# A change to a kernel

A Trainium2 kernel in raw Bass. Each change is traced through the code before it is run; then its result is given, and at the end why.

## The inputs

The reference program's inputs, by name, type and shape:

~~~text
x: float32 [128, 32, 512]
cond_128: float32 [128, 128]
L0_cond_W0: float32 [128, 128]
L0_cond_b0: float32 [128]
L0_cond_W1: float32 [128, 128]
L0_cond_b1: float32 [128]
L0_cond_W2: float32 [128, 8]
L0_cond_b2: float32 [8]
L0_cond_weight: float32 [8, 32, 32, 1]
L0_cond_bias_k: float32 [8, 32]
L0_ffn_W_base: float32 [512, 512]
L0_ffn_b_base: float32 [512]
L0_ffn_A_w: float32 [16, 512]
L0_ffn_B_w: float32 [512, 16]
L0_ffn_router_w: float32 [8, 512]
L0_ffn_cores: float32 [8, 16, 16]
~~~

## The kernel

This version passes the check below.

~~~python
from contextlib import ExitStack
import concourse.bass as bass
from concourse import mybir
F32 = mybir.dt.float32
F32R = mybir.dt.float32r
ALU = mybir.AluOpType
ACT = mybir.ActivationFunctionType
AX_X = mybir.AxisListType.X
P = 128
GROUP = 4
LAG = 2
def adaln_ffn(nc, x, cond, W0, b0, W1, b1, W2, b2, weight, bias_k, W_base, b_base, A_w, B_w,
              router_w, cores, out):
    BATCH, CH, D = x.shape
    KC = W2.shape[1]
    O = W_base.shape[0]
    E, R, _ = cores.shape
    SPT = P // CH
    TILES = BATCH * CH // P
    GROUPS = TILES // GROUP
    DC = D // P
    OH = O // 2
    SM = R + E
    SH = SM // 2
    HC = OH + SH
    SCALING = 2.0
    IH = CH // 2
    assert E * R == P and O % 2 == 0 and D % P == 0 and TILES % GROUP == 0
    MID_H, MID_L, MID_H2, BIAS = 0, 32, 64, 96
    NBIAS = 5
    x_t = x.rearrange("(g j s) c d -> g j (s c) d", j=GROUP, s=SPT)
    out_t = out.rearrange("(g j s) c d -> g j (s c) d", j=GROUP, s=SPT)
    with ExitStack() as ctx:
        def sb(name, shape, dt=F32):
            return ctx.enter_context(nc.sbuf_tensor(name, shape, dt))
        def ps(name, shape):
            return ctx.enter_context(nc.psum_tensor(name, shape, F32))
        def sem(name):
            return ctx.enter_context(nc.semaphore(name))
        aggw_dram = nc.dram_tensor("aggw_scratch", (BATCH, CH * CH), F32).ap()
        aggb_dram = nc.dram_tensor("aggb_scratch", (2, BATCH, CH), F32).ap()
        ident = sb("ident", [P, P])
        ones_r = sb("ones_r", [P, P], F32R)
        samemask = sb("samemask", [P, SPT])
        cond_sb = sb("cond_sb", [P, P])
        condT = sb("condT", [P, P])
        W0_sb = sb("W0_sb", [P, P])
        W1_sb = sb("W1_sb", [P, P])
        W2_sb = sb("W2_sb", [P, KC])
        b0_col = sb("b0_col", [P, 1])
        b1_col = sb("b1_col", [P, 1])
        b2_bc = sb("b2_bc", [P, KC])
        h1T = sb("h1T", [P, P])
        h2T = sb("h2T", [P, P])
        clog = sb("clog", [P, KC])
        cnmax = sb("cnmax", [P, 1])
        cexp = sb("cexp", [P, KC])
        csum = sb("csum", [P, 1])
        crinv = sb("crinv", [P, 1])
        att = sb("att", [P, KC])
        attT = sb("attT", [KC, P])
        kw = sb("kw", [KC, CH, CH])
        kb = sb("kb", [KC, SPT, CH])
        aggw_sb = sb("aggw_sb", [P, CH, CH])
        aggb_hl = sb("aggb_hl", [P, 2, CH], F32R)
        aggw_c = sb("aggw_c", [P, TILES, CH])
        aggb_col = sb("aggb_col", [P, TILES])
        bias_rows = sb("bias_rows", [P, TILES * P])
        Wb_sb = sb("Wb_sb", [P, O // P, D])
        ar_sb = sb("ar_sb", [SM, D])
        Bw_sb = sb("Bw_sb", [P, O // P, R])
        bb_row = sb("bb_row", [1, O])
        cores_sb = sb("cores_sb", [P, R])
        WT_h = sb("WT_h", [P, DC, 2, HC], F32R)
        WT_l = sb("WT_l", [P, DC, 2, HC], F32R)
        wsum_s = sb("wsum_s", [P, SM])
        row_src = sb("row_src", [1, NBIAS, O], F32R)
        core_h = sb("core_h", [P, BIAS], F32R)
        core_l = sb("core_l", [P, BIAS], F32R)
        tail_w = sb("tail_w", [P, O], F32R)
        x_sb = sb("x_sb", [P, GROUP, D])
        xres = sb("xres", [P, GROUP, D])
        xT_h = sb("xT_h", [P, 2, DC, P], F32R)
        xT_l = sb("xT_l", [P, 2, DC, P], F32R)
        u_h = sb("u_h", [P, GROUP, 2, HC], F32R)
        u_l = sb("u_l", [P, GROUP, 2, HC], F32R)
        ablk = sb("ablk", [P, SPT, CH])
        ablk_h = sb("ablk_h", [P, 2, SPT, CH], F32R)
        ablk_l = sb("ablk_l", [P, 2, SPT, CH], F32R)
        small = sb("small", [P, SM])
        nmax = sb("nmax", [P, 1])
        eprob = sb("eprob", [P, E])
        esum = sb("esum", [P, 1])
        rinv = sb("rinv", [P, 1])
        z = sb("z", [P, E, R])
        zT_h = sb("zT_h", [P, P], F32R)
        zT_l = sb("zT_l", [P, P], F32R)
        tail_s = sb("tail_s", [P, 2, P], F32R)
        out_sb = sb("out_sb", [P, GROUP, O])
        pm = [ps("pm0", [P, 2, 512]), ps("pm1", [P, 2, 512])]
        pu = [ps("pu0", [P, 512]), ps("pu1", [P, 512])]
        px = ps("px", [P, 512])
        pz = ps("pz", [P, 512])
        pzT = pz[:, 0:P]
        pmT = pz[0:BIAS, P:2 * P]
        ld_cond, ld_w0, ld_w1, ld_w2 = sem("ld_cond"), sem("ld_w0"), sem("ld_w1"), sem("ld_w2")
        ld_b01, ld_b2, ld_kw, ld_kb = sem("ld_b01"), sem("ld_b2"), sem("ld_kw"), sem("ld_kb")
        ld_wb, ld_ar, ld_bw, ld_bb = sem("ld_wb"), sem("ld_ar"), sem("ld_bw"), sem("ld_bb")
        ld_cores = sem("ld_cores")
        ld_x = [sem(f"ld_x{j}") for j in range(GROUP)]
        x_kept = [sem(f"x_kept{j}") for j in range(GROUP)]
        stored = [sem(f"stored{j}") for j in range(GROUP)]
        scratch_out, aggw_back, rows_back = sem("scratch_out"), sem("aggw_back"), sem("rows_back")
        tail_rows = sem("tail_rows")
        consts, ident_ok, rows_set = sem("consts"), sem("ident_ok"), sem("rows_set")
        condT_ps, condT_ok = sem("condT_ps"), sem("condT_ok")
        h1_ps, h1_ok, h2_ps, h2_ok = sem("h1_ps"), sem("h1_ok"), sem("h2_ps"), sem("h2_ok")
        clog_ps, clog_ok, cnmax_ok, cexp_ok = sem("clog_ps"), sem("clog_ok"), sem("cnmax_ok"), sem("cexp_ok")
        crinv_ok, att_ok, attT_ps, attT_ok = sem("crinv_ok"), sem("att_ok"), sem("attT_ps"), sem("attT_ok")
        aggw_ps, aggw_a, aggw_d = sem("aggw_ps"), sem("aggw_a"), sem("aggw_d")
        aggb_ps, aggb_hl_ok, aggb_col_ok = sem("aggb_ps"), sem("aggb_hl_ok"), sem("aggb_col_ok")
        arT_ps, arT_h_ok, arT_l_ok = sem("arT_ps"), sem("arT_h_ok"), sem("arT_l_ok")
        wT_ps, wT_h_ok, wT_l_ok = sem("wT_ps"), sem("wT_h_ok"), sem("wT_l_ok")
        wsum_ps, row_h_ok, row_l_ok, wsum_s_ok = sem("wsum_ps"), sem("row_h_ok"), sem("row_l_ok"), sem("wsum_s_ok")
        bwT_ps, bwT_h_ok, bwT_l_ok = sem("bwT_ps"), sem("bwT_h_ok"), sem("bwT_l_ok")
        core_h_ok, core_l_ok = sem("core_h_ok"), sem("core_l_ok")
        xT_ps, xT_h_ok, xT_l_ok = sem("xT_ps"), sem("xT_h_ok"), sem("xT_l_ok")
        u_ps = [sem("u_ps0"), sem("u_ps1")]
        u_h_ok = [sem("u_h_ok0"), sem("u_h_ok1")]
        u_l_ok = [sem("u_l_ok0"), sem("u_l_ok1")]
        small_ok, nmax_ok, eprob_ok, rinv_ok, z_ok = (
            sem("small_ok"), sem("nmax_ok"), sem("eprob_ok"), sem("rinv_ok"), sem("z_ok"))
        zT_ps, zT_h_ok, zT_l_ok = sem("zT_ps"), sem("zT_h_ok"), sem("zT_l_ok")
        mT_ps, mT_h_ok, mT_l_ok = sem("mT_ps"), sem("mT_h_ok"), sem("mT_l_ok")
        ablk_f_ok, ablk_h_ok, ablk_ok, brow_ok = (
            sem("ablk_f_ok"), sem("ablk_h_ok"), sem("ablk_ok"), sem("brow_ok"))
        mix_ps = [sem("mix_ps0"), sem("mix_ps1")]
        tail_ps = [sem("tail_ps0"), sem("tail_ps1")]
        final_ok = [sem("final_ok0"), sem("final_ok1")]
        block = ctx.enter_context(nc.Block())
        def tile_of(g, j):
            return g * GROUP + j
        def nth_of_parity(g, j):
            return g * (GROUP // 2) + j // 2
        def wait_past(eng, semaphore, n):
            if not (isinstance(n, int) and n <= 0):
                eng.wait_ge(semaphore, n)
        def back(g, j, n):
            return (g, j - n) if j >= n else (g - 1, j - n + GROUP)
        def ahead(g, j):
            return (g, j + 1) if j + 1 < GROUP else (g + 1, 0)
        def real(g, j):
            return not isinstance(g, int) or 0 <= tile_of(g, j) < TILES
        def first(g, j, t):
            return isinstance(g, int) and tile_of(g, j) == t
        def run(eng, step, before_loop=None):
            for j in range(GROUP):
                step(0, j)
                if before_loop:
                    before_loop(j)
            for j in range(GROUP):
                step(1, j)
            with eng.Fori(2, GROUPS - 1) as g:
                for j in range(GROUP):
                    step(g, j)
            for j in range(GROUP):
                step(GROUPS - 1, j)
            for j in range(LAG + 1):
                step(GROUPS, j)
        @block.sync
        def _(sp):
            sp.dma_start(cond_sb[:], cond).then_inc(ld_cond, 16)
            sp.dma_start(W0_sb[:], W0).then_inc(ld_w0, 16)
            sp.dma_start(W1_sb[:], W1).then_inc(ld_w1, 16)
            sp.dma_start(ar_sb[0:R, :], A_w).then_inc(ld_ar, 16)
            sp.dma_start(ar_sb[R:SM, :], router_w).then_inc(ld_ar, 16)
            sp.dma_start(Wb_sb[:, 2:4, :],
                         W_base[2 * P:4 * P, :].rearrange("(c p) d -> p c d", p=P)).then_inc(ld_wb, 16)
            for j in range(GROUP):
                sp.dma_start(x_sb[:, j, :], x_t[0, j]).then_inc(ld_x[j], 16)
            sp.dma_start(Bw_sb[:], B_w.rearrange("(c p) r -> p c r", p=P)).then_inc(ld_bw, 16)
            sp.dma_start(bb_row[:], b_base.unsqueeze(0)).then_inc(ld_bb, 16)
            sp.wait_ge(aggw_a, 1)
            sp.wait_ge(aggw_d, 1)
            sp.dma_start(aggw_dram, aggw_sb[:].rearrange("b i o -> b (i o)")).then_inc(scratch_out, 16)
            sp.wait_ge(aggb_hl_ok, 2)
            sp.dma_start(aggb_dram.rearrange("h b o -> b h o"), aggb_hl[:].bitcast(F32)).then_inc(scratch_out, 16)
            sp.wait_ge(scratch_out, 32)
            back_t = aggw_dram.rearrange("(t s) (i o) -> s i t o", s=SPT, i=CH)
            for s in range(SPT):
                sp.dma_start(aggw_c[s * CH:(s + 1) * CH, :, :], back_t[s]).then_inc(aggw_back, 16)
            sp.wait_ge(rows_set, 1)
            for r, part in enumerate((0, 0, 1)):
                sp.dma_start(bias_rows[BIAS + r:BIAS + r + 1, :],
                             aggb_dram[part:part + 1].rearrange("h b o -> h (b o)")).then_inc(rows_back, 16)
            def store(g, j):
                sp.wait_ge(final_ok[j % 2], nth_of_parity(g, j) + 1)
                sp.dma_start(out_t[g, j], out_sb[:, j, :]).then_inc(stored[j], 16)
            def keep_x(g, j):
                sp.wait_ge(ld_x[j], 16 * (g + 1))
                sp.dma_start(xres[:, j, :], x_sb[:, j, :]).then_inc(x_kept[j], 16)
            def next_x(g, j):
                sp.wait_ge(xT_ps, tile_of(g, j) + 1)
                sp.wait_ge(x_kept[j], 16 * (g + 1))
                sp.dma_start(x_sb[:, j, :], x_t[g + 1, j]).then_inc(ld_x[j], 16)
            def step(g, j):
                r = back(g, j, LAG + 1)
                if real(*r):
                    store(*r)
                if real(g, j):
                    keep_x(g, j)
                    if real(g + 1, j):
                        next_x(g, j)
            def bias_rows_of_tail(j):
                if j == 0:
                    sp.wait_ge(row_h_ok, 3)
                    sp.wait_ge(row_l_ok, 2)
                    for r in range(NBIAS):
                        sp.dma_start(tail_w[BIAS + r:BIAS + r + 1, :].bitcast(F32),
                                     row_src[0:1, r, :].bitcast(F32)).then_inc(tail_rows, 16)
            run(sp, step, bias_rows_of_tail)
            for j in range(GROUP):
                sp.wait_ge(stored[j], 16 * GROUPS)
        @block.gpsimd
        def _(pool):
            pool.memset(ident[:], 0.0).then_inc(ident_ok, 1)
            pool.wait_ge(ident_ok, 1)
            pool.affine_select(out=ident[:], in_=ident[:], compare_op=ALU.not_equal, fill=1.0, base=0,
                               pattern=[[-1, P]], channel_multiplier=1).then_inc(ident_ok, 1)
            pool.dma_start(b0_col[:], b0.unsqueeze(1)).then_inc(ld_b01, 16)
            pool.dma_start(b1_col[:], b1.unsqueeze(1)).then_inc(ld_b01, 16)
            pool.dma_start(W2_sb[:], W2).then_inc(ld_w2, 16)
            pool.dma_start(b2_bc[:], b2.unsqueeze(0).to_broadcast([P, KC])).then_inc(ld_b2, 16)
            pool.dma_start(kw[:], weight.rearrange("k o i one -> k o (i one)")).then_inc(ld_kw, 16)
            pool.dma_start(kb[:], bias_k.unsqueeze(1).to_broadcast([KC, SPT, CH])).then_inc(ld_kb, 16)
            pool.dma_start(cores_sb[:], cores.rearrange("e r q -> (e r) q")).then_inc(ld_cores, 16)
            pool.wait_ge(ident_ok, 2)
            pool.memset(bias_rows[BIAS:P, :], 1.0).then_inc(rows_set, 1)
            pool.wait_ge(rows_set, 1)
            pool.wait_ge(consts, 2 + SPT)
            pool.wait_ge(aggw_back, 16 * SPT)
            def mixing_matrix(g, j):
                m = tile_of(g, j)
                par = j % 2
                wait_past(pool, ablk_ok, m)
                wait_past(pool, brow_ok, m)
                wait_past(pool, mix_ps[par], nth_of_parity(g, j))
                aggw_t = aggw_c[:, bass.ds(m, 1), :].to_broadcast([P, SPT, CH])
                mask = samemask[:].unsqueeze(2).to_broadcast([P, SPT, CH])
                pool.tensor_tensor(ablk[:], aggw_t, mask, ALU.mult).then_inc(ablk_f_ok, 1)
                pool.tensor_tensor(ablk_h[:, par], aggw_t, mask, ALU.mult).then_inc(ablk_h_ok, 1)
                pool.wait_ge(ablk_f_ok, m + 1)
                pool.wait_ge(ablk_h_ok, m + 1)
                pool.tensor_tensor(ablk_l[:, par], ablk[:], ablk_h[:, par].bitcast(F32),
                                   ALU.subtract).then_inc(ablk_ok, 1)
                if first(g, j, 0):
                    pool.wait_ge(rows_back, 16 * 3)
                wait_past(pool, tail_ps[par], nth_of_parity(g, j))
                pool.wait_ge(ablk_ok, m + 1)
                pool.tensor_copy(tail_s[BIAS:P, par, :],
                                 bias_rows[BIAS:P, bass.ds(m * P, P)]).then_inc(brow_ok, 1)
            for j in range(GROUP):
                mixing_matrix(0, j)
            with pool.Fori(1, GROUPS) as g:
                for j in range(GROUP):
                    mixing_matrix(g, j)
        @block.tensor
        def _(pe):
            def transposes_x(g, j):
                t = tile_of(g, j)
                pe.wait_ge(ld_x[j], 16 * (g + 1))
                wait_past(pe, xT_l_ok, t)
                for k in range(DC):
                    last = pe.transpose(px[:, k * P:(k + 1) * P], x_sb[:, j, k * P:(k + 1) * P], ident[:])
                last.then_inc(xT_ps, 1)
            def product(g, j, half):
                t = tile_of(g, j)
                if half == 0:
                    pe.wait_ge(xT_l_ok, t + 1)
                wait_past(pe, u_l_ok[half], t)
                for k in range(DC):
                    if first(g, j, 0) and half == 0:
                        pe.wait_ge(wT_l_ok, k + 1)
                    for n, (s, w) in enumerate(((xT_h, WT_h), (xT_h, WT_l), (xT_l, WT_h))):
                        last = pe.matmul(pu[half][:, 0:HC], s[:, j % 2, k, :], w[:, k, half, :],
                                         start=(k == 0 and n == 0), stop=(k == DC - 1 and n == 2))
                last.then_inc(u_ps[half], 1)
            def mix(g, j):
                m = tile_of(g, j)
                par = j % 2
                pe.wait_ge(ablk_ok, m + 1)
                wait_past(pe, final_ok[par], nth_of_parity(g, j))
                for half in range(2):
                    pe.wait_ge(u_l_ok[half], m + 1)
                    for n, (s, w) in enumerate(((ablk_h, u_h), (ablk_h, u_l), (ablk_l, u_h))):
                        last = pe.matmul(pm[par][:, half, 0:HC], s[:, par].rearrange("p s o -> p (s o)"),
                                         w[:, j, half, :], start=(n == 0), stop=(n == 2))
                last.then_inc(mix_ps[par], 1)
            def z_transpose(g, j):
                m = tile_of(g, j)
                wait_past(pe, mT_l_ok, m)
                pe.wait_ge(z_ok, m + 1)
                pe.transpose(pzT, z[:].rearrange("p e r -> p (e r)"), ident[:]).then_inc(zT_ps, 1)
            def core_product(g, j):
                pe.wait_ge(zT_l_ok, tile_of(g, j) + 1)
                for n, (s, w) in enumerate(((core_h, zT_h), (core_h, zT_l), (core_l, zT_h))):
                    last = pe.matmul(pmT, s[:], w[:], start=(n == 0), stop=(n == 2))
                last.then_inc(mT_ps, 1)
            def tail(g, j):
                m = tile_of(g, j)
                par = j % 2
                pe.wait_ge(mT_l_ok, m + 1)
                pe.wait_ge(brow_ok, m + 1)
                for half in range(2):
                    last = pe.matmul(pm[par][:, half, 0:OH], tail_s[:, par, :],
                                     tail_w[:, half * OH:(half + 1) * OH],
                                     start=False, stop=True, skip_group_check=True)
                last.then_inc(tail_ps[par], 1)
            pe.wait_ge(ident_ok, 2)
            pe.wait_ge(ld_cond, 16)
            pe.transpose(pz[:, 0:P], cond_sb[:], ident[:]).then_inc(condT_ps, 1)
            pe.wait_ge(ld_w0, 16)
            pe.wait_ge(condT_ok, 1)
            pe.matmul(pz[:, P:2 * P], W0_sb[:], condT[:], start=True, stop=True).then_inc(h1_ps, 1)
            pe.wait_ge(ld_w1, 16)
            pe.wait_ge(h1_ok, 1)
            pe.matmul(pz[:, 0:P], W1_sb[:], h1T[:], start=True, stop=True).then_inc(h2_ps, 1)
            pe.wait_ge(ld_ar, 32)
            for k in range(DC):
                last = pe.transpose(px[:, k * SM:(k + 1) * SM], ar_sb[:, k * P:(k + 1) * P], ident[0:SM, 0:SM])
            last.then_inc(arT_ps, 1)
            pe.wait_ge(ld_w2, 16)
            pe.wait_ge(h2_ok, 1)
            pe.matmul(pz[:, P:P + KC], h2T[:], W2_sb[:], start=True, stop=True).then_inc(clog_ps, 1)
            pe.wait_ge(ld_wb, 32)
            def transposes_w(k):
                for c in range(O // P):
                    last = pe.transpose(pm[k // 2][:, k % 2, c * P:(c + 1) * P],
                                        Wb_sb[:, c, k * P:(k + 1) * P], ident[:])
                last.then_inc(wT_ps, 1)
            transposes_w(0)
            transposes_w(1)
            pe.wait_ge(att_ok, 1)
            pe.transpose(pz[0:KC, 0:P], att[:], ident[:]).then_inc(attT_ps, 1)
            transposes_w(2)
            pe.wait_ge(ld_kw, 16)
            pe.wait_ge(ld_kb, 16)
            pe.wait_ge(attT_ok, 1)
            for h in range(2):
                pe.matmul(pu[h][:], attT[:], kw[:, :, h * IH:(h + 1) * IH].rearrange("k o i -> k i o"),
                          start=True, stop=True).then_inc(aggw_ps, 1)
            pe.matmul(pz[:, 0:CH], attT[:], kb[:, 0, :], start=True, stop=True)
            pe.matmul(pz[:, P:2 * P], kb[:].rearrange("k s o -> k (s o)"), attT[:],
                      start=True, stop=True).then_inc(aggb_ps, 1)
            transposes_w(3)
            pe.wait_ge(arT_l_ok, 1)
            transposes_x(0, 0)
            pe.wait_ge(aggw_a, 1)
            pe.wait_ge(aggw_d, 1)
            def column_sums():
                pe.wait_ge(consts, 2)
                pe.wait_ge(wT_l_ok, DC)
                for half in range(2):
                    for k in range(DC):
                        for n, w in enumerate((WT_h, WT_l)):
                            last = pe.matmul(pm[0][:, half, 0:HC], ones_r[:], w[:, k, half, :],
                                             start=(k == 0 and n == 0), stop=(k == DC - 1 and n == 1))
                last.then_inc(wsum_ps, 1)
            def transposes_bw():
                pe.wait_ge(ld_bw, 16)
                for c in range(O // P):
                    last = pe.transpose(pm[1][0:R, 0, c * P:(c + 1) * P], Bw_sb[:, c, :], ident[:])
                last.then_inc(bwT_ps, 1)
            def step(g, j):
                m, r = back(g, j, LAG), back(g, j, LAG + 1)
                if first(g, j, LAG):
                    pe.wait_ge(wsum_s_ok, 1)
                    pe.wait_ge(row_l_ok, 1)
                if first(g, j, LAG + 1):
                    pe.wait_ge(bwT_l_ok, 1)
                    pe.wait_ge(tail_rows, 16 * NBIAS)
                if real(*m):
                    mix(*m)
                if real(*ahead(g, j)):
                    transposes_x(*ahead(g, j))
                if real(*r):
                    tail(*r)
                if real(g, j):
                    product(g, j, 0)
                if first(g, j, 0):
                    column_sums()
                    transposes_bw()
                if first(g, j, LAG):
                    pe.wait_ge(aggb_col_ok, SPT)
                    pe.wait_ge(core_l_ok, 1)
                if real(*m):
                    z_transpose(*m)
                if real(g, j):
                    product(g, j, 1)
                if real(*m):
                    core_product(*m)
            run(pe, step)
        @block.scalar
        def _(act):
            act.dma_start(Wb_sb[:, 0:2, :],
                          W_base[0:2 * P, :].rearrange("(c p) d -> p c d", p=P)).then_inc(ld_wb, 16)
            def high_xT(g, j):
                act.wait_ge(xT_ps, tile_of(g, j) + 1)
                act.activation(xT_h[:, j % 2].rearrange("p c t -> p (c t)"), px[:], ACT.Copy).then_inc(xT_h_ok, 1)
            def high_u(g, j, half):
                act.wait_ge(u_ps[half], tile_of(g, j) + 1)
                act.activation(u_h[:, j, half, :], pu[half][:, 0:HC], ACT.Copy).then_inc(u_h_ok[half], 1)
            def exps(g, j):
                act.wait_ge(nmax_ok, tile_of(g, j) + 1)
                act.activation(eprob[:], small[:, R:SM], ACT.Exp, bias=nmax[:, 0:1],
                               accum_out=esum[:, 0:1]).then_inc(eprob_ok, 1)
            def high_zT(g, j):
                act.wait_ge(zT_ps, tile_of(g, j) + 1)
                act.activation(zT_h[:], pzT, ACT.Copy).then_inc(zT_h_ok, 1)
            def high_mT(g, j):
                act.wait_ge(mT_ps, tile_of(g, j) + 1)
                act.activation(tail_s[0:BIAS, j % 2, :], pmT, ACT.Copy).then_inc(mT_h_ok, 1)
            def high_w(k):
                act.wait_ge(wT_ps, k + 1)
                act.activation(WT_h[:, k, :, 0:OH], pm[k // 2][:, k % 2, :].rearrange("p (h o) -> p h o", h=2),
                               ACT.Copy).then_inc(wT_h_ok, 1)
            act.wait_ge(ld_b01, 32)
            act.wait_ge(h1_ps, 1)
            act.activation(h1T[:], pz[:, P:2 * P], ACT.Gelu, bias=b0_col[:, 0:1]).then_inc(h1_ok, 1)
            act.wait_ge(h2_ps, 1)
            act.activation(h2T[:], pz[:, 0:P], ACT.Gelu, bias=b1_col[:, 0:1]).then_inc(h2_ok, 1)
            act.wait_ge(cnmax_ok, 1)
            act.activation(cexp[:], clog[:], ACT.Exp, bias=cnmax[:, 0:1], accum_out=csum[:, 0:1]).then_inc(cexp_ok, 1)
            act.wait_ge(arT_ps, 1)
            act.activation(WT_h[:, :, :, OH:HC],
                           px[:, 0:DC * SM].rearrange("p (c h s) -> p c h s", c=DC, h=2),
                           ACT.Copy).then_inc(arT_h_ok, 1)
            high_w(0)
            high_w(1)
            act.wait_ge(aggw_ps, 1)
            act.activation(aggw_sb[:, 0:IH, :].rearrange("b i o -> b (i o)"), pu[0][:], ACT.Copy).then_inc(aggw_a, 1)
            high_w(2)
            high_w(3)
            high_xT(0, 0)
            def biases():
                act.wait_ge(wsum_ps, 1)
                for r in range(0, 3, 2):
                    act.activation(row_src[0:1, r, :].rearrange("p (h o) -> p h o", h=2), pm[0][0:1, :, 0:OH],
                                   ACT.Copy).then_inc(row_h_ok, 1)
                act.wait_ge(ld_bb, 16)
                act.activation(row_src[0:1, 3, :], bb_row[:], ACT.Copy).then_inc(row_h_ok, 1)
            def low_rank_weights():
                act.wait_ge(bwT_ps, 1)
                act.wait_ge(consts, 2)
                for row in (MID_H, MID_L):
                    act.activation(tail_w[row:row + R, :], pm[1][0:R, 0, :], ACT.Copy,
                                   scale=SCALING).then_inc(bwT_h_ok, 1)
                act.wait_ge(ld_cores, 16)
                act.activation(core_h[:].rearrange("p (n c) -> p n c", n=3)[:, :, 0:R],
                               cores_sb[:].unsqueeze(1).to_broadcast([P, 3, R]), ACT.Copy).then_inc(core_h_ok, 1)
            def step(g, j):
                m, r = back(g, j, LAG), back(g, j, LAG + 1)
                if real(*r):
                    high_mT(*r)
                if real(*m):
                    exps(*m)
                if real(*ahead(g, j)):
                    high_xT(*ahead(g, j))
                if real(*m):
                    high_zT(*m)
                if real(g, j):
                    high_u(g, j, 0)
                if first(g, j, 0):
                    biases()
                if real(g, j):
                    high_u(g, j, 1)
                if first(g, j, 0):
                    low_rank_weights()
            run(act, step)
        @block.vector
        def _(dve):
            def low(out_, psum, high):
                return dve.tensor_tensor(out_, psum, high.bitcast(F32), ALU.subtract)
            def low_xT(g, j):
                dve.wait_ge(xT_h_ok, tile_of(g, j) + 1)
                low(xT_l[:, j % 2].rearrange("p c t -> p (c t)"), px[:],
                    xT_h[:, j % 2].rearrange("p c t -> p (c t)")).then_inc(xT_l_ok, 1)
            def low_u(g, j, half):
                dve.wait_ge(u_h_ok[half], tile_of(g, j) + 1)
                low(u_l[:, j, half, :], pu[half][:, 0:HC], u_h[:, j, half, :]).then_inc(u_l_ok[half], 1)
            def small_columns(g, j):
                m = tile_of(g, j)
                par = j % 2
                dve.wait_ge(mix_ps[par], nth_of_parity(g, j) + 1)
                wait_past(dve, z_ok, m)
                dve.scalar_tensor_tensor(out=small[:].rearrange("p (h s) -> p h s", h=2),
                                         in0=wsum_s[:].rearrange("p (h s) -> p h s", h=2),
                                         scalar=aggb_col[:, bass.ds(m, 1)],
                                         in1=pm[par][:, :, OH:HC],
                                         op0=ALU.mult, op1=ALU.add).then_inc(small_ok, 1)
                dve.wait_ge(small_ok, m + 1)
                dve.tensor_reduce(nmax[:], small[:, R:SM], AX_X, ALU.max, negate=True).then_inc(nmax_ok, 1)
            def routed(g, j):
                m = tile_of(g, j)
                dve.wait_ge(eprob_ok, m + 1)
                dve.reciprocal(rinv[:], esum[:]).then_inc(rinv_ok, 1)
                wait_past(dve, zT_ps, m)
                dve.wait_ge(rinv_ok, m + 1)
                dve.scalar_tensor_tensor(out=z[:], in0=small[:, 0:R].unsqueeze(1).to_broadcast([P, E, R]),
                                         scalar=rinv[:, 0:1], in1=eprob[:].unsqueeze(2).to_broadcast([P, E, R]),
                                         op0=ALU.mult, op1=ALU.mult).then_inc(z_ok, 1)
            def low_zT(g, j):
                dve.wait_ge(zT_h_ok, tile_of(g, j) + 1)
                low(zT_l[:], pzT, zT_h[:]).then_inc(zT_l_ok, 1)
            def low_mT(g, j):
                dve.wait_ge(mT_h_ok, tile_of(g, j) + 1)
                low(tail_s[MID_L:MID_L + R, j % 2, :], pz[MID_L:MID_L + R, P:2 * P],
                    tail_s[MID_L:MID_L + R, j % 2, :]).then_inc(mT_l_ok, 1)
            def final(g, j):
                par = j % 2
                dve.wait_ge(x_kept[j], 16 * (g + 1))
                wait_past(dve, stored[j], 16 * g)
                dve.wait_ge(tail_ps[par], nth_of_parity(g, j) + 1)
                dve.tensor_tensor(out_sb[:, j, :].rearrange("p (h o) -> p h o", h=2), pm[par][:, :, 0:OH],
                                  xres[:, j, :].rearrange("p (h o) -> p h o", h=2),
                                  ALU.add).then_inc(final_ok[par], 1)
            def low_w(k):
                dve.wait_ge(wT_h_ok, k + 1)
                low(WT_l[:, k, :, 0:OH], pm[k // 2][:, k % 2, :].rearrange("p (h o) -> p h o", h=2),
                    WT_h[:, k, :, 0:OH]).then_inc(wT_l_ok, 1)
            dve.memset(samemask[:], 0.0).then_inc(consts, 1)
            dve.memset(core_h[:].bitcast(F32), 0.0)
            dve.memset(core_l[:].bitcast(F32), 0.0)
            dve.memset(tail_w[:].bitcast(F32), 0.0)
            dve.memset(ones_r[:].bitcast(F32), 1.0).then_inc(consts, 1)
            dve.wait_ge(consts, 2)
            for s in range(SPT):
                dve.memset(samemask[s * CH:(s + 1) * CH, s:s + 1], 1.0).then_inc(consts, 1)
            dve.wait_ge(condT_ps, 1)
            dve.tensor_copy(condT[:], pz[:, 0:P]).then_inc(condT_ok, 1)
            dve.wait_ge(ld_b2, 16)
            dve.wait_ge(clog_ps, 1)
            dve.tensor_tensor(clog[:], pz[:, P:P + KC], b2_bc[:], ALU.add).then_inc(clog_ok, 1)
            dve.wait_ge(clog_ok, 1)
            dve.tensor_reduce(cnmax[:], clog[:], AX_X, ALU.max, negate=True).then_inc(cnmax_ok, 1)
            dve.wait_ge(cexp_ok, 1)
            dve.reciprocal(crinv[:], csum[:]).then_inc(crinv_ok, 1)
            dve.wait_ge(crinv_ok, 1)
            dve.tensor_scalar(att[:], cexp[:], crinv[:, 0:1], None, ALU.mult).then_inc(att_ok, 1)
            dve.wait_ge(arT_h_ok, 1)
            low(WT_l[:, :, :, OH:HC], px[:, 0:DC * SM].rearrange("p (c h s) -> p c h s", c=DC, h=2),
                WT_h[:, :, :, OH:HC]).then_inc(arT_l_ok, 1)
            dve.wait_ge(attT_ps, 1)
            dve.tensor_copy(attT[:], pz[0:KC, 0:P]).then_inc(attT_ok, 1)
            low_w(0)
            low_w(1)
            dve.wait_ge(aggw_ps, 2)
            dve.tensor_copy(aggw_sb[:, IH:CH, :].rearrange("b i o -> b (i o)"), pu[1][:]).then_inc(aggw_d, 1)
            dve.wait_ge(aggb_ps, 1)
            dve.tensor_copy(aggb_hl[:, 0, :], pz[:, 0:CH]).then_inc(aggb_hl_ok, 1)
            dve.wait_ge(aggb_hl_ok, 1)
            low(aggb_hl[:, 1, :], pz[:, 0:CH], aggb_hl[:, 0, :]).then_inc(aggb_hl_ok, 1)
            low_w(2)
            low_w(3)
            low_xT(0, 0)
            for s in range(SPT):
                dve.tensor_copy(aggb_col[s * CH:(s + 1) * CH, :],
                                pz[s * CH:(s + 1) * CH, P:2 * P].rearrange("p (t s) -> p s t", s=SPT)[:, s, :]
                                ).then_inc(aggb_col_ok, 1)
            def biases():
                dve.wait_ge(row_h_ok, 2)
                low(row_src[0:1, 1, :].rearrange("p (h o) -> p h o", h=2), pm[0][0:1, :, 0:OH],
                    row_src[0:1, 0, :].rearrange("p (h o) -> p h o", h=2)).then_inc(row_l_ok, 1)
                dve.tensor_copy(wsum_s[:].rearrange("p (h s) -> p h s", h=2), pm[0][:, :, OH:HC]).then_inc(wsum_s_ok, 1)
                dve.wait_ge(row_h_ok, 3)
                low(row_src[0:1, 4, :], bb_row[:], row_src[0:1, 3, :]).then_inc(row_l_ok, 1)
            def low_rank_weights():
                dve.wait_ge(bwT_h_ok, 2)
                dve.scalar_tensor_tensor(out=tail_w[MID_H2:MID_H2 + R, :], in0=pm[1][0:R, 0, :], scalar=SCALING,
                                         in1=tail_w[MID_H:MID_H + R, :].bitcast(F32),
                                         op0=ALU.mult, op1=ALU.subtract).then_inc(bwT_l_ok, 1)
                dve.wait_ge(core_h_ok, 1)
                low(core_l[:, 0:R], cores_sb[:], core_h[:, 0:R])
                for row in (MID_L, MID_H2):
                    last = low(core_l[:, row:row + R], cores_sb[:], core_h[:, 0:R])
                last.then_inc(core_l_ok, 1)
            def step(g, j):
                before, m, r = back(g, j, 1), back(g, j, LAG), back(g, j, LAG + 1)
                if real(*r):
                    low_mT(*r)
                if first(g, j, LAG):
                    dve.wait_ge(wsum_s_ok, 1)
                    dve.wait_ge(aggb_col_ok, SPT)
                if real(*m):
                    small_columns(*m)
                if real(*before) and not first(g, j, 1):
                    low_u(*before, 1)
                if real(*m):
                    routed(*m)
                if real(*r):
                    final(*r)
                if real(*ahead(g, j)):
                    low_xT(*ahead(g, j))
                if real(*m):
                    low_zT(*m)
                if real(g, j):
                    low_u(g, j, 0)
                if first(g, j, 0):
                    biases()
                    low_u(0, 0, 1)
                    low_rank_weights()
            run(dve, step)
_INS = ['x', 'cond_128', 'L0_cond_W0', 'L0_cond_b0', 'L0_cond_W1', 'L0_cond_b1', 'L0_cond_W2', 'L0_cond_b2',
        'L0_cond_weight', 'L0_cond_bias_k', 'L0_ffn_W_base', 'L0_ffn_b_base', 'L0_ffn_A_w', 'L0_ffn_B_w',
        'L0_ffn_router_w', 'L0_ffn_cores']
def kernel(**inputs):
    import numpy as _np
    import concourse.bacc as _bacc
    from concourse import mybir as _mybir
    from concourse.bass_utils import run_bass_kernel_spmd as _run
    nc = _bacc.Bacc("TRN2", target_bir_lowering=False, num_devices=1)
    arrays, args = {}, []
    for name in _INS:
        a = _np.ascontiguousarray(inputs[name])
        arrays[f"in_{name}_dram"] = a
        args.append(nc.dram_tensor(f"in_{name}_dram", a.shape, _mybir.dt.from_np(a.dtype), kind="ExternalInput").ap())
    out = nc.dram_tensor("out_0_dram", inputs['x'].shape, _mybir.dt.float32, kind="ExternalOutput").ap()
    adaln_ffn(nc, *args, out)
    r = _run(nc, [arrays], core_ids=[0])
    return r.results[0]["out_0_dram"]
~~~

## The check

Each version is built for the chip and then run in the instruction-level simulator with its race detector on. The run must end, and the outputs must be finite and agree with the reference within bounds. A version can fail by a data race, a semaphore race, a deadlock, NaN or inf, wrong values, a read of memory that it has not written, or a refusal by the build. The simulator fills memory that was never written with NaN and refuses most reads of bytes that still belong to an earlier tile.

## Change 1, to the kernel above

~~~diff
--- before.py
+++ after.py
@@ -9,6 +9,7 @@
 P = 128
 GROUP = 4
 LAG = 2
+WARM = (9, 5, 4, 0)
 def adaln_ffn(nc, x, cond, W0, b0, W1, b1, W2, b2, weight, bias_k, W_base, b_base, A_w, B_w,
               router_w, cores, out):
     BATCH, CH, D = x.shape
@@ -37,8 +38,6 @@
             return ctx.enter_context(nc.psum_tensor(name, shape, F32))
         def sem(name):
             return ctx.enter_context(nc.semaphore(name))
-        aggw_dram = nc.dram_tensor("aggw_scratch", (BATCH, CH * CH), F32).ap()
-        aggb_dram = nc.dram_tensor("aggb_scratch", (2, BATCH, CH), F32).ap()
         ident = sb("ident", [P, P])
         ones_r = sb("ones_r", [P, P], F32R)
         samemask = sb("samemask", [P, SPT])
@@ -103,16 +102,18 @@
         pz = ps("pz", [P, 512])
         pzT = pz[:, 0:P]
         pmT = pz[0:BIAS, P:2 * P]
+        aggw_dram = nc.dram_tensor("aggw_scratch", (TILES, P, CH), F32).ap()
         ld_cond, ld_w0, ld_w1, ld_w2 = sem("ld_cond"), sem("ld_w0"), sem("ld_w1"), sem("ld_w2")
         ld_b01, ld_b2, ld_kw, ld_kb = sem("ld_b01"), sem("ld_b2"), sem("ld_kw"), sem("ld_kb")
-        ld_wb, ld_ar, ld_bw, ld_bb = sem("ld_wb"), sem("ld_ar"), sem("ld_bw"), sem("ld_bb")
+        ld_ar, ld_bw, ld_bb = sem("ld_ar"), sem("ld_bw"), sem("ld_bb")
+        ld_wb = [sem(f"ld_wb{k}") for k in range(DC)]
         ld_cores = sem("ld_cores")
         ld_x = [sem(f"ld_x{j}") for j in range(GROUP)]
         x_kept = [sem(f"x_kept{j}") for j in range(GROUP)]
         stored = [sem(f"stored{j}") for j in range(GROUP)]
         scratch_out, aggw_back, rows_back = sem("scratch_out"), sem("aggw_back"), sem("rows_back")
         tail_rows = sem("tail_rows")
-        consts, ident_ok, rows_set = sem("consts"), sem("ident_ok"), sem("rows_set")
+        consts, ident_ok, rows_set, table_ok = sem("consts"), sem("ident_ok"), sem("rows_set"), sem("table_ok")
         condT_ps, condT_ok = sem("condT_ps"), sem("condT_ok")
         h1_ps, h1_ok, h2_ps, h2_ok = sem("h1_ps"), sem("h1_ok"), sem("h2_ps"), sem("h2_ok")
         clog_ps, clog_ok, cnmax_ok, cexp_ok = sem("clog_ps"), sem("clog_ok"), sem("cnmax_ok"), sem("cexp_ok")
@@ -169,30 +170,34 @@
                 step(GROUPS, j)
         @block.sync
         def _(sp):
+            def load_wb(k):
+                sp.dma_start(Wb_sb[:, :, k * P:(k + 1) * P],
+                             W_base[:, k * P:(k + 1) * P].rearrange("(c p) d -> p c d", p=P)).then_inc(ld_wb[k], 16)
             sp.dma_start(cond_sb[:], cond).then_inc(ld_cond, 16)
             sp.dma_start(W0_sb[:], W0).then_inc(ld_w0, 16)
             sp.dma_start(W1_sb[:], W1).then_inc(ld_w1, 16)
+            sp.dma_start(x_sb[:, 0, :], x_t[0, 0]).then_inc(ld_x[0], 16)
+            load_wb(0)
+            load_wb(1)
             sp.dma_start(ar_sb[0:R, :], A_w).then_inc(ld_ar, 16)
             sp.dma_start(ar_sb[R:SM, :], router_w).then_inc(ld_ar, 16)
-            sp.dma_start(Wb_sb[:, 2:4, :],
-                         W_base[2 * P:4 * P, :].rearrange("(c p) d -> p c d", p=P)).then_inc(ld_wb, 16)
-            for j in range(GROUP):
+            load_wb(2)
+            load_wb(3)
+            for j in range(1, GROUP):
                 sp.dma_start(x_sb[:, j, :], x_t[0, j]).then_inc(ld_x[j], 16)
             sp.dma_start(Bw_sb[:], B_w.rearrange("(c p) r -> p c r", p=P)).then_inc(ld_bw, 16)
             sp.dma_start(bb_row[:], b_base.unsqueeze(0)).then_inc(ld_bb, 16)
             sp.wait_ge(aggw_a, 1)
             sp.wait_ge(aggw_d, 1)
-            sp.dma_start(aggw_dram, aggw_sb[:].rearrange("b i o -> b (i o)")).then_inc(scratch_out, 16)
+            sp.dma_start(aggw_dram.rearrange("t (s i) o -> (t s) (i o)", s=SPT),
+                         aggw_sb[:].rearrange("b i o -> b (i o)")).then_inc(scratch_out, 16)
+            sp.wait_ge(scratch_out, 16)
+            sp.dma_start(aggw_c[:], aggw_dram.rearrange("t p o -> p t o")).then_inc(aggw_back, 16)
+            sp.wait_ge(rows_set, 1)
             sp.wait_ge(aggb_hl_ok, 2)
-            sp.dma_start(aggb_dram.rearrange("h b o -> b h o"), aggb_hl[:].bitcast(F32)).then_inc(scratch_out, 16)
-            sp.wait_ge(scratch_out, 32)
-            back_t = aggw_dram.rearrange("(t s) (i o) -> s i t o", s=SPT, i=CH)
-            for s in range(SPT):
-                sp.dma_start(aggw_c[s * CH:(s + 1) * CH, :, :], back_t[s]).then_inc(aggw_back, 16)
-            sp.wait_ge(rows_set, 1)
             for r, part in enumerate((0, 0, 1)):
                 sp.dma_start(bias_rows[BIAS + r:BIAS + r + 1, :],
-                             aggb_dram[part:part + 1].rearrange("h b o -> h (b o)")).then_inc(rows_back, 16)
+                             aggb_hl[:, part, :].bitcast(F32)).then_inc(rows_back, 16)
             def store(g, j):
                 sp.wait_ge(final_ok[j % 2], nth_of_parity(g, j) + 1)
                 sp.dma_start(out_t[g, j], out_sb[:, j, :]).then_inc(stored[j], 16)
@@ -238,7 +243,7 @@
             pool.memset(bias_rows[BIAS:P, :], 1.0).then_inc(rows_set, 1)
             pool.wait_ge(rows_set, 1)
             pool.wait_ge(consts, 2 + SPT)
-            pool.wait_ge(aggw_back, 16 * SPT)
+            pool.wait_ge(aggw_back, 16)
             def mixing_matrix(g, j):
                 m = tile_of(g, j)
                 par = j % 2
@@ -316,36 +321,45 @@
                                      tail_w[:, half * OH:(half + 1) * OH],
                                      start=False, stop=True, skip_group_check=True)
                 last.then_inc(tail_ps[par], 1)
-            pe.wait_ge(ident_ok, 2)
-            pe.wait_ge(ld_cond, 16)
-            pe.transpose(pz[:, 0:P], cond_sb[:], ident[:]).then_inc(condT_ps, 1)
-            pe.wait_ge(ld_w0, 16)
-            pe.wait_ge(condT_ok, 1)
-            pe.matmul(pz[:, P:2 * P], W0_sb[:], condT[:], start=True, stop=True).then_inc(h1_ps, 1)
-            pe.wait_ge(ld_w1, 16)
-            pe.wait_ge(h1_ok, 1)
-            pe.matmul(pz[:, 0:P], W1_sb[:], h1T[:], start=True, stop=True).then_inc(h2_ps, 1)
-            pe.wait_ge(ld_ar, 32)
-            for k in range(DC):
-                last = pe.transpose(px[:, k * SM:(k + 1) * SM], ar_sb[:, k * P:(k + 1) * P], ident[0:SM, 0:SM])
-            last.then_inc(arT_ps, 1)
-            pe.wait_ge(ld_w2, 16)
-            pe.wait_ge(h2_ok, 1)
-            pe.matmul(pz[:, P:P + KC], h2T[:], W2_sb[:], start=True, stop=True).then_inc(clog_ps, 1)
-            pe.wait_ge(ld_wb, 32)
+            def keep_busy(n):
+                for _ in range(n):
+                    pe.transpose(pm[1][:, 1, 0:P], ident[:], ident[:])
             def transposes_w(k):
+                pe.wait_ge(ld_wb[k], 16)
                 for c in range(O // P):
                     last = pe.transpose(pm[k // 2][:, k % 2, c * P:(c + 1) * P],
                                         Wb_sb[:, c, k * P:(k + 1) * P], ident[:])
                 last.then_inc(wT_ps, 1)
+            pe.wait_ge(ident_ok, 2)
+            keep_busy(WARM[0])
+            pe.wait_ge(ld_cond, 16)
+            pe.transpose(pz[:, 0:P], cond_sb[:], ident[:]).then_inc(condT_ps, 1)
+            keep_busy(WARM[1])
+            pe.wait_ge(ld_w0, 16)
+            pe.wait_ge(condT_ok, 1)
+            pe.matmul(pz[:, P:2 * P], W0_sb[:], condT[:], start=True, stop=True).then_inc(h1_ps, 1)
+            keep_busy(WARM[2])
+            pe.wait_ge(ld_w1, 16)
+            pe.wait_ge(h1_ok, 1)
+            pe.matmul(pz[:, 0:P], W1_sb[:], h1T[:], start=True, stop=True).then_inc(h2_ps, 1)
+            transposes_x(0, 0)
+            keep_busy(WARM[3])
+            pe.wait_ge(ld_w2, 16)
+            pe.wait_ge(h2_ok, 1)
+            pe.matmul(pz[:, P:P + KC], h2T[:], W2_sb[:], start=True, stop=True).then_inc(clog_ps, 1)
             transposes_w(0)
             transposes_w(1)
+            pe.wait_ge(ld_ar, 32)
+            for k in range(DC):
+                last = pe.transpose(pu[1][:, k * SM:(k + 1) * SM], ar_sb[:, k * P:(k + 1) * P], ident[0:SM, 0:SM])
+            last.then_inc(arT_ps, 1)
             pe.wait_ge(att_ok, 1)
             pe.transpose(pz[0:KC, 0:P], att[:], ident[:]).then_inc(attT_ps, 1)
             transposes_w(2)
             pe.wait_ge(ld_kw, 16)
             pe.wait_ge(ld_kb, 16)
             pe.wait_ge(attT_ok, 1)
+            pe.wait_ge(arT_l_ok, 1)
             for h in range(2):
                 pe.matmul(pu[h][:], attT[:], kw[:, :, h * IH:(h + 1) * IH].rearrange("k o i -> k i o"),
                           start=True, stop=True).then_inc(aggw_ps, 1)
@@ -353,10 +367,6 @@
             pe.matmul(pz[:, P:2 * P], kb[:].rearrange("k s o -> k (s o)"), attT[:],
                       start=True, stop=True).then_inc(aggb_ps, 1)
             transposes_w(3)
-            pe.wait_ge(arT_l_ok, 1)
-            transposes_x(0, 0)
-            pe.wait_ge(aggw_a, 1)
-            pe.wait_ge(aggw_d, 1)
             def column_sums():
                 pe.wait_ge(consts, 2)
                 pe.wait_ge(wT_l_ok, DC)
@@ -373,6 +383,9 @@
                 last.then_inc(bwT_ps, 1)
             def step(g, j):
                 m, r = back(g, j, LAG), back(g, j, LAG + 1)
+                if first(g, j, 0):
+                    pe.wait_ge(aggw_a, 1)
+                    pe.wait_ge(aggw_d, 1)
                 if first(g, j, LAG):
                     pe.wait_ge(wsum_s_ok, 1)
                     pe.wait_ge(row_l_ok, 1)
@@ -402,8 +415,6 @@
             run(pe, step)
         @block.scalar
         def _(act):
-            act.dma_start(Wb_sb[:, 0:2, :],
-                          W_base[0:2 * P, :].rearrange("(c p) d -> p c d", p=P)).then_inc(ld_wb, 16)
             def high_xT(g, j):
                 act.wait_ge(xT_ps, tile_of(g, j) + 1)
                 act.activation(xT_h[:, j % 2].rearrange("p c t -> p (c t)"), px[:], ACT.Copy).then_inc(xT_h_ok, 1)
@@ -424,24 +435,26 @@
                 act.wait_ge(wT_ps, k + 1)
                 act.activation(WT_h[:, k, :, 0:OH], pm[k // 2][:, k % 2, :].rearrange("p (h o) -> p h o", h=2),
                                ACT.Copy).then_inc(wT_h_ok, 1)
+            act.wait_ge(consts, 1)
+            act.activation(eprob[:, 0:SPT], samemask[:], ACT.Gelu).then_inc(table_ok, 1)
             act.wait_ge(ld_b01, 32)
             act.wait_ge(h1_ps, 1)
             act.activation(h1T[:], pz[:, P:2 * P], ACT.Gelu, bias=b0_col[:, 0:1]).then_inc(h1_ok, 1)
             act.wait_ge(h2_ps, 1)
             act.activation(h2T[:], pz[:, 0:P], ACT.Gelu, bias=b1_col[:, 0:1]).then_inc(h2_ok, 1)
+            high_xT(0, 0)
             act.wait_ge(cnmax_ok, 1)
             act.activation(cexp[:], clog[:], ACT.Exp, bias=cnmax[:, 0:1], accum_out=csum[:, 0:1]).then_inc(cexp_ok, 1)
+            high_w(0)
             act.wait_ge(arT_ps, 1)
             act.activation(WT_h[:, :, :, OH:HC],
-                           px[:, 0:DC * SM].rearrange("p (c h s) -> p c h s", c=DC, h=2),
+                           pu[1][:, 0:DC * SM].rearrange("p (c h s) -> p c h s", c=DC, h=2),
                            ACT.Copy).then_inc(arT_h_ok, 1)
-            high_w(0)
             high_w(1)
+            high_w(2)
             act.wait_ge(aggw_ps, 1)
             act.activation(aggw_sb[:, 0:IH, :].rearrange("b i o -> b (i o)"), pu[0][:], ACT.Copy).then_inc(aggw_a, 1)
-            high_w(2)
             high_w(3)
-            high_xT(0, 0)
             def biases():
                 act.wait_ge(wsum_ps, 1)
                 for r in range(0, 3, 2):
@@ -543,26 +556,26 @@
             dve.tensor_tensor(clog[:], pz[:, P:P + KC], b2_bc[:], ALU.add).then_inc(clog_ok, 1)
             dve.wait_ge(clog_ok, 1)
             dve.tensor_reduce(cnmax[:], clog[:], AX_X, ALU.max, negate=True).then_inc(cnmax_ok, 1)
+            low_xT(0, 0)
             dve.wait_ge(cexp_ok, 1)
             dve.reciprocal(crinv[:], csum[:]).then_inc(crinv_ok, 1)
             dve.wait_ge(crinv_ok, 1)
             dve.tensor_scalar(att[:], cexp[:], crinv[:, 0:1], None, ALU.mult).then_inc(att_ok, 1)
-            dve.wait_ge(arT_h_ok, 1)
-            low(WT_l[:, :, :, OH:HC], px[:, 0:DC * SM].rearrange("p (c h s) -> p c h s", c=DC, h=2),
-                WT_h[:, :, :, OH:HC]).then_inc(arT_l_ok, 1)
             dve.wait_ge(attT_ps, 1)
             dve.tensor_copy(attT[:], pz[0:KC, 0:P]).then_inc(attT_ok, 1)
             low_w(0)
+            dve.wait_ge(arT_h_ok, 1)
+            low(WT_l[:, :, :, OH:HC], pu[1][:, 0:DC * SM].rearrange("p (c h s) -> p c h s", c=DC, h=2),
+                WT_h[:, :, :, OH:HC]).then_inc(arT_l_ok, 1)
             low_w(1)
+            low_w(2)
             dve.wait_ge(aggw_ps, 2)
             dve.tensor_copy(aggw_sb[:, IH:CH, :].rearrange("b i o -> b (i o)"), pu[1][:]).then_inc(aggw_d, 1)
             dve.wait_ge(aggb_ps, 1)
             dve.tensor_copy(aggb_hl[:, 0, :], pz[:, 0:CH]).then_inc(aggb_hl_ok, 1)
             dve.wait_ge(aggb_hl_ok, 1)
             low(aggb_hl[:, 1, :], pz[:, 0:CH], aggb_hl[:, 0, :]).then_inc(aggb_hl_ok, 1)
-            low_w(2)
             low_w(3)
-            low_xT(0, 0)
             for s in range(SPT):
                 dve.tensor_copy(aggb_col[s * CH:(s + 1) * CH, :],
                                 pz[s * CH:(s + 1) * CH, P:2 * P].rearrange("p (t s) -> p s t", s=SPT)[:, s, :]
~~~

### Trace

1. The diff in its order.
- Adds `WARM = (9, 5, 4, 0)`.
- Drops `aggb_dram`; `aggw_dram` becomes `(TILES, P, CH)`.
- `ld_wb` becomes `DC` semaphores; `table_ok` is new.
- sync: W_base arrives by column block, x tile 0 early; `aggw_c` comes back in one DMA; `bias_rows` is filled from `aggb_hl` directly.
- gpsimd: the `aggw_back` threshold is 16.
- tensor: `keep_busy` writes `pm[1][:, 1, 0:P]`; `transposes_x(0, 0)` moves up; the A/router transposes go to `pu[1]`; the `arT_l_ok`, `aggw_a` and `aggw_d` waits move.
- scalar: the W_base load goes; a Gelu of `samemask` into `eprob[:, 0:SPT]` is new; the evacuations are reordered.
- vector: the order of `low_xT(0, 0)`, `low_w` and the A/router low part changes.

2. Sizes. `pu[h]` takes CH·IH = 512 columns, so CH = 32, SPT = 4. `aggw_sb` has 128 batches, so TILES = 32, GROUPS = 8. `px[:]` is DC·P = 512, so DC = 4, and O = 512. R is at most 32 (MID_L = 32), so E is at least 4 and `eprob[:, 0:4]` is in bounds. Semaphores total about 101.

3. Does the new scratch layout keep values? The write view `"t (s i) o -> (t s) (i o)"` has t stride 4096, s 1024, i 32, o 1; both merges are contiguous and give [128, 1024], batch b = 4t+s. The read gives `aggw_c[s*32+i, t, o]` = weight of batch 4t+s, i, o. The old `back_t[s]` gave the same element. `sp.wait_ge(scratch_out, 16)` is the full count of the only write. Pool waits for 16 from the only return DMA. Closed.

4. `bias_rows[BIAS + r:...]` is [1, 4096]; its source `aggb_hl[:, part, :].bitcast(F32)` is [128, 32]. Both have 4096 elements, and partition-major reading gives (b o), the old order. Is the differing shape legal? The Trainium skill, on how k is chosen (DMA page), takes a divisor of both sides' slowest dims. It does not say what the builder asserts; some build risk stays. Order: `rows_set` covers the memset and `aggb_hl_ok` 2 covers both halves. `rows_back` reaches 48 as waited.

5. W_base. `load_wb(k)` fills `Wb_sb[:, :, k*P:(k+1)*P]` for all four c, which is exactly what `transposes_w(k)` reads after `pe.wait_ge(ld_wb[k], 16)`. Each semaphore has one DMA. Closed.

6. `keep_busy`: 9, 5, 4 and 0 transposes of `ident` into `pm[1]` bank 1, after `ident_ok` 2. The next user is `transposes_w(3)`, also on PE. The Trainium skill (tensor engine page) states that matmuls start and complete in program order. No other engine touches that bank before `wT_ps` 4. Closed.

7. `px`. `transposes_x(0, 0)` is now the first writer; ACT reads after `xT_ps` 1, DVE after `xT_h_ok` 1. The next write, tile 1 in step (0,0), waits for `xT_l_ok` 1. Closed.

8. `pu[1]`. The A/router transposes write DC·SM columns, under 512. ACT waits `arT_ps`, DVE waits `arT_h_ok` and increments `arT_l_ok`; PE waits for that before the `aggw` matmuls overwrite the bank. `pu[0]` and `pu[1]` are next written by `product(0, 0, ...)`; the moved `aggw_a` and `aggw_d` waits stand at the top of step (0,0), before it. Closed.

9. `pz`. Condition transpose, then `condT_ok`, h1, `h1_ok`, h2, `h2_ok`, clog; the attention transpose follows `att_ok`, which comes after DVE's read of clog. The aggb matmuls follow `attT_ok`. No overlap in the bank.

10. Can the reordered prologue lock?
- PE: condT, h1, h2, x, clog, w0, w1, arT, (att_ok) attT, w2, (attT_ok, arT_l_ok) aggw, aggb, w3.
- ACT: h1, h2, `high_xT`, exp, w0, arT, w1, w2, aggw, w3.
- DVE: condT, clog, cnmax, `low_xT`, att, attT, w0, arT, w1, w2, aggw, aggb, w3.
`low_xT` needs `high_xT`, which needs only `xT_ps` and h2. `arT_l_ok` needs `high_w(0)` and arT, both produced by PE before its wait. `high_w(2)` needs `wT_ps` 3, raised before PE stops at `arT_l_ok`. No cycle.

11. The new ACT instruction: `act.wait_ge(consts, 1)` then `act.activation(eprob[:, 0:SPT], samemask[:], ACT.Gelu).then_inc(table_ok, 1)`. Who has written `samemask`? `dve.memset(samemask[:], 0.0).then_inc(consts, 1)` raises `consts` to 1, and only DVE increments it, so the read is of written bytes. `eprob` is next written by ACT itself in `exps(0, 0)`, behind ACT's wait on `cnmax_ok`, which follows from `h2_ok` through PE and DVE and so covers the Gelu. Gelu(0) is finite.

12. Does anything write `samemask` after that? DVE goes on: memsets of `core_h`, `core_l`, `tail_w`, then `ones_r` with `consts` 2, then `dve.wait_ge(consts, 2)`, and for s = 0..3 `dve.memset(samemask[s * CH:(s + 1) * CH, s:s + 1], 1.0)`. ACT's read covers `samemask[:]`, columns 0 to 3 on all 128 partitions, so each of the four memsets hits bytes that it reads. For s = 0 that is column 0 of partitions 0 to 31.

13. What orders the ACT read before these writes? It would have to be a DVE wait on something ACT raises with or after the Gelu, directly or through another engine. DVE's only wait before them is `consts` 2, met by its own increments. `table_ok` is incremented by the Gelu and no engine waits on it. DVE's first wait with ACT behind it is `clog_ps` (through h1 and h2), after the loop. The reverse order is missing too: ACT waits for 1, not 2 + SPT = 6.

14. Could duration hide it? Four memsets stand between, but ACT may first pay a table load of about 1.3 µs plus drain, as the Trainium skill's activation page gives. No semaphore closes the gap in either case. The value goes only to `eprob`, overwritten later, so results stay right; the race is still a real unordered read and write of SBUF.

15. Weighing. Scratch layout, W_base blocks, `px`, `pu[1]`, `pz` and the order of the prologue hold. The one firm fault is the Gelu's read of `samemask` against the four DVE memsets, unordered on every schedule and met at the very start. The lesser risk is a builder refusal of the [1, 4096] against [128, 32] DMA. The forecast is a data race reported on `samemask`.

Verdict before the run: it fails with a data race (chance of passing: 6 in 100).

### Result

The version failed with a data race.

~~~text
RaceCondition: Single-core race (core 0)
WRITE(samemask) without proper synchronization with prior op READ(samemask) which is Activation instruction #1, but this WRITE is only synchronized with Activation instructions through #0.
Prior Instruction I-1440 : ACT Activation wait:S[consts]>=1 out=[dt.float32@eprob_set:[[8, 128], [1, 4]]] in=[dt.float32@samemask_set:[[4, 128], [1, 4]], 0, 1, 0] func=ActivationFunctionType.Gelu  update:S[table_ok]++1
Current Instruction I-1704 : DVE Memset wait:S[consts]>=2 out=[dt.float32@samemask_set:[[4, 32], [1, 1]]] mode=Const constant=1065353216  update:S[consts]++1
  Fi
~~~

## Trying a fix

Steps 12 and 13 found it: I-1440 is the Gelu behind `consts` 1, and I-1704 a [1, 1] memset over 32 partitions of `samemask` behind `consts` 2. The read must follow all SPT memsets, so ACT needs the count 2 + SPT. The message is cut after "Fi".

~~~diff
--- before.py
+++ after.py
@@ -436,5 +436,5 @@
                 act.activation(WT_h[:, k, :, 0:OH], pm[k // 2][:, k % 2, :].rearrange("p (h o) -> p h o", h=2),
                                ACT.Copy).then_inc(wT_h_ok, 1)
-            act.wait_ge(consts, 1)
+            act.wait_ge(consts, 2 + SPT)
             act.activation(eprob[:, 0:SPT], samemask[:], ACT.Gelu).then_inc(table_ok, 1)
             act.wait_ge(ld_b01, 32)
~~~

The count 2 + SPT = 6 is reached only after the last `samemask` memset, and nothing writes that tensor afterwards. DVE reaches 6 without waiting on ACT, so no cycle arises. The Gelu then reads zeros and ones, and `eprob` is overwritten before use. The remaining risk is a second fault in the reordered prologue or the new scratch layout that the early stop hid; the recount of semaphores and banks finds none. Chance of passing: 91 in 100.

The patched version passed the check.

The run confirms that the race on `samemask` is gone and that nothing else stops the patched version in the check; it was not run on a chip. The patch cures the fault. "The read must follow all SPT memsets" is too strong: a DVE wait on `table_ok` before those memsets would also order the pair. Given up is the Gelu's overlap with the memsets from `core_h` on. `table_ok` still has no waiter.

## Why change 1 failed

The rule comes from the message: a write needs synchronization with another engine's prior read of the same bytes. An increment without a waiter, as on `table_ok`, gives none. Before the change ACT did not read `samemask`. Its only reader was Pool, behind `pool.wait_ge(consts, 2 + SPT)`, after the last write.

On a chip the overlap is possible, but by the code it harms no result. The read cannot disturb the memsets, and the Gelu's output in `eprob` is overwritten by `exps` before any use. In effect only the checker objects (chip behaviour not run).

The trace in hindsight. The forecast was right. Steps 11 to 13 decided it, and they hold. Step 14 rightly adds that the results stay correct; its count of four memsets in between (`core_h`, `core_l`, `tail_w`, `ones_r`) holds. The semaphore total of 101 in step 2 recounts correctly. Step 4 left a doubt about the build with the [1, 4096] against [128, 32] DMA. The patched version keeps that DMA, so the doubt is settled for the build and the simulator. The patched version also keeps the new scratch layout and the reordered prologue.

To carry over. When a new instruction reads an existing buffer, check that every write of the bytes it reads, the later ones as well as the first, is ordered before or after the read. A completion semaphore that has no waiter orders nothing.
